# A change to a kernel

A Trainium2 kernel in raw Bass. Each change is traced through the code before it is run; then its result is given, and at the end why.

## The kernel

This version passes the check below. Parts that the changes do not touch are left out, as marked.

~~~python
from contextlib import ExitStack
import concourse.bass as bass
from concourse import mybir
F32 = mybir.dt.float32
F32R = mybir.dt.float32r
I32 = mybir.dt.int32
ALU = mybir.AluOpType
ACT = mybir.ActivationFunctionType
AX = mybir.AxisListType
P = 128
HEADS, HD = 16, 64
SCALE = 8.0
# ... lines 13 to 16 left out
SPREAD = 64
class Chain:
    def __init__(self, eng, sem):
        self.eng, self.sem, self.n = eng, sem, 0
    def put(self, instruction):
        self.n += 1
        instruction.then_inc(self.sem, 1)
    def do(self, instruction):
        self.put(instruction)
        self.eng.wait_ge(self.sem, self.n)
# ... lines 27 to 34 left out
def flamingo_block(nc, x, ctx_in, g_xattn, g_ffn, Wq, Wkv, Wo, null_kv, q_scale, k_scale,
                   ln_in_g, ln_in_b, ln_ctx_g, ln_ctx_b, ln_out_g, ln_out_b,
                   WmT, WpT, Wc1T, Wc2T, WqT, out):
    B, N, D = x.shape
# ... lines 39 to 43 left out
    INNER = HEADS * HD
    TILES = B * N // P
# ... lines 46 to 50 left out
    DK = D // P
    FULL = WmT.shape[1]
    ITER = FULL // 3
    FT = ITER // P
    FTF = FULL // P
    HID = Wc1T.shape[1]
# ... lines 57 to 60 left out
    QC = TILES // QT
    NEW_MAX = R * ITER * B
    xt = x.rearrange("b (c k p) d -> p (b c k) d", p=P, k=CT)
    ot = out.rearrange("b (c k p) d -> (b c) p k d", p=P, k=CT)
    wm_v = WmT.rearrange("(k p) f -> p k f", p=P)
    wp_v = WpT.rearrange("(j p) c -> p j c", p=P)
    es = ExitStack()
    with es:
        def sem(name):
            return es.enter_context(nc.semaphore(name))
        LO = 16512
        END = nc.sbuf_usable_end
        top = [LO]
        def place(name, shape, dt, offset=None):
            nbytes = 4
            for s in shape[1:]:
                nbytes *= s
            nbytes = (nbytes + 31) // 32 * 32
            if offset is None:
                offset = top[0]
                top[0] += nbytes
                assert top[0] <= END, (name, top[0], END)
            assert offset + nbytes <= END, name
            return nc.alloc_sbuf_tensor_at(name, shape, dt, offset=offset)
        es.enter_context(nc.sbuf_tensor("fence", [P, (END - LO) // 4 - 8], F32))
        SMALL = 1176
        ident = place("ident", [P, P], F32)
        ones_b = place("ones_b", [P, P], F32)
        small = place("small", [P, SMALL], F32)
        part_i = place("part_i", [P, 1], I32)
# ... lines 91 to 100 stand in the diff
        XN = DK * QW * 4
        xnh, xnl = [], []
        for c in range(QC):
            xnh.append(place(f"xnh{c}", [P, DK, QW], F32R))
            xnl.append(place(f"xnl{c}", [P, DK, QW], F32R))
        o_xn1 = o_xn + QC * XN
        o_a = top[0]
        AB = DK * PACK * 4
        Ah = [place(f"Ah{b}", [P, DK, PACK], F32R, o_a + 2 * AB * b) for b in range(B)]
        Al = [place(f"Al{b}", [P, DK, PACK], F32R, o_a + 2 * AB * b + AB) for b in range(B)]
        top[0] += 2 * AB * B
        o_vw = top[0]
        VWB = KT * D * 4
        VW = [place(f"VW{b}", [P, KT, 2, D], F32R, o_vw + 2 * VWB * b) for b in range(B)]
        VWh, VWl = ([VW[b][:, :, a, :] for b in range(B)] for a in range(2))
        top[0] += 2 * VWB * B
        o_wq = top[0]
        Wqh = place("Wqh", [P, DK, INNER], F32R)
        Wql = place("Wql", [P, DK, INNER], F32R)
        o_end = top[0]
        o_sq = top[0]
        sq_a = place("sq_a", [P, INNER], F32)
        z = place("z", [P, CT, D], F32)
        xf = place("xf", [P, DK, QW], F32)
        o_e = top[0]
        E = place("E", [P, 2, KT * P], F32)
        ph = place("ph", [P, KT, P], F32R)
        pl = place("pl", [P, KT, P], F32R)
        ob = place("ob", [P, 2, D], F32)
        u = place("u", [P, 2, D], F32)
        o_raw = top[0]
        wm_raw = place("wm_raw", [P, DK, ITER], F32)
        wp_raw = place("wp_raw", [P, FT, D], F32)
        o_top = top[0]
        sq = (sq_a, place("sq_b", [P, INNER], F32))
        wq_raw = place("wq_raw", [P, DK, INNER], F32, o_vw)
        Wkv_s = place("Wkv_s", [P, DK, 2 * INNER], F32, o_vw + 8192)
        wqT = place("wqT", [P, PAIRS, D], F32, o_vw + 3 * 8192)
        ksq = place("ksq", [KEYS, B, INNER], F32, o_vw + 4 * 8192)
        kn = place("kn", [KEYS, B, INNER], F32, o_a)
        cT = place("cT", [P, DK, B * J], F32, o_a + 2 * AB)
        cx = place("cx", [J, B, D], F32, o_a + 2 * AB + 2048)
        cz = place("cz", [J, B, D], F32, o_a + 2 * AB + 4096)
        KB = place("KB", [P, B, PAIRS, PAIRW], F32, o_xn1 + QC * XN - B * PAIRS * PAIRW * 4)
        assert B * PAIRS * PAIRW * 4 <= (QC - 2) * XN
        VB = place("VB", [P, PAIRS, B, PADW], F32, o_e)
        Wo_s = place("Wo_s", [P, PAIRS, D], F32, o_e + PAIRS * B * PADW * 4)
        assert o_e + PAIRS * B * PADW * 4 + PAIRS * D * 4 <= o_top
        Wmh = place("Wmh", [P, DK, ITER], F32R, o_xn)
        Wml = place("Wml", [P, DK, ITER], F32R, o_xn + DK * ITER * 4)
        assert 2 * DK * ITER * 4 <= QC * XN
        Wph = place("Wph", [P, FT, D], F32R, o_wq)
        Wpl = place("Wpl", [P, FT, D], F32R, o_wq + FT * D * 4)
        HW = FT * CW * 4
        hh_a = place("hh_a", [P, FT, CW], F32R, o_vw)
        hl_a = place("hl_a", [P, FT, CW], F32R, o_a)
        hh_b = place("hh_b", [P, FT, CW], F32R, o_a + 2 * AB)
        hl_b = place("hl_b", [P, FT, CW], F32R, o_vw + 2 * VWB)
        assert HW <= 2 * AB and HW + DK * CW * 4 <= 2 * VWB
        hh = [hh_a, hh_a, hh_b, hh_a]
        hl = [hl_a, hl_a, hl_b, hl_a]
        xch_a = place("xch_a", [P, DK, CW], F32R, o_vw + HW)
        xcl_a = place("xcl_a", [P, DK, CW], F32R, o_sq)
        xch_b = place("xch_b", [P, DK, CW], F32R, o_xn1)
        xcl_b = place("xcl_b", [P, DK, CW], F32R, o_xn1 + DK * CW * 4)
# ... lines 166 to 174 stand in the diff
        BS = (2, 3, 4)
        BT = (5, 6)
        BV = 7
        BH = (0, 1, 5, 6)
        BC = (3, 4)
        BCF = ((5, 6), (5, 6), (3, 4), (3, 4))
        def cuts(t):
            return [slice(0, P), slice(P, D)] if t == TILES - 1 else [slice(0, D)]
        def y_bank(t):
            return t % 2 if t < 6 else t - 4 if t < 8 else (2, 7)[t % 2]
        col = {}
        used = [0]
        def cols(name, n):
            col[name] = slice(used[0], used[0] + n)
            used[0] += n
            return small[:, col[name]]
        XG = [(0, 4), (4, 8), (8, 12), (12, 16)]
        RG = [(0, 4), (4, 8), (8, 12), (12, 16)]
        gates = cols("gates", 2)
        tg = cols("tg", 2)
        par = cols("par", 14)
        in_gb = par.rearrange("p (k a) -> p a k", k=DK)[:, 0:2, :]
        cx_gb = par.rearrange("p (k a) -> p a k", k=DK)[:, 2:4, :]
        sc2 = par[:, 4:6]
        nv = par[:, 6:7]
        qk = cols("qk", 1)
        st_x = cols("st_x", 6 * (TILES - CT)).rearrange("p (k s) -> p k s", k=TILES - CT)
        mv_x = cols("mv_x", 2 * (TILES - CT)).rearrange("p (k s) -> p k s", k=TILES - CT)
        vr_x = cols("vr_x", 2 * (TILES - CT)).rearrange("p (s k) -> p s k", s=2)
        rs_all = cols("rs_all", B + TILES)
# ... lines 205 to 222 left out
        plT = cols("plT", DK * B).rearrange("p (k b) -> p k b", k=DK)
        srch = cols("srch", 16)
        cmax = cols("cmax", 3)
        onec = cols("onec", 1)
        assert used[0] <= SMALL, used[0]
        g_at = [o_xn]
        def later(name, shape, dt=F32):
# ... lines 230 to 234 left out
            assert g_at[0] <= o_end, name
# ... lines 236 to 241 left out
        gwp = later("gwp", [P, D])
        grow = later("grow", [P, FULL])
        gtmp = later("gtmp", [P, FULL])
        geq = later("geq", [P, FULL])
        gidx = later("gidx", [P, FULL])
        gidx_i = later("gidx_i", [P, FULL], I32)
# ... lines 248 to 250 left out
        gr = later("gr", [HID, B, P])
# ... lines 252 to 256 left out
        gs = later("gs", [P, 32])
        gout = later("gout", [P, 2, CT, D])
        x_in = [sem(f"x_in{g}") for g in range(len(XG))]
        gate_in, wq_in, wk_in, wv_in, wo_in, wqT_in, ctx_dma, par_in, nullk_in, wm_in, wc_in = map(
            sem, ("gate_in", "wq_in", "wk_in", "wv_in", "wo_in", "wqT_in", "ctx_dma", "par_in", "nullk_in", "wm_in",
                  "wc_in"))
        y_out = [sem(f"y_out{c}") for c in range(CH)]
        y_last = sem("y_last")
        consts = sem("consts")
        zeroed = sem("zeroed")
        pool_chain, dve_chain, act_chain = sem("pool_chain"), sem("dve_chain"), sem("act_chain")
        tanh_done, g_done = sem("tanh_done"), sem("g_done")
        wq_hi, wq_lo = sem("wq_hi"), sem("wq_lo")
        nbc_ready = sem("nbc_ready")
        nbx_ready, z_ready, z_more, pe_xT, xn_full, xn_hi, xn_lo = map(
            sem, ("nbx_ready", "z_ready", "z_more", "pe_xT", "xn_full", "xn_hi", "xn_lo"))
        pe_q, squared, ss_ready, rq_max, rq_guess, rq_ready = map(
            sem, ("pe_q", "squared", "ss_ready", "rq_max", "rq_guess", "rq_ready"))
        pe_scores, scaled, exped, den_ready, normed = map(
            sem, ("pe_scores", "scaled", "exped", "den_ready", "normed"))
        pe_pT, p_hi, p_lo = sem("pe_pT"), sem("p_hi"), sem("p_lo")
        pe_vw, o_copied, o_added, u_ready, x1_ready = map(sem, ("pe_vw", "o_copied", "o_added", "u_ready", "x1_ready"))
        var_ready, rs_guess, rs_ready = sem("var_ready"), sem("rs_guess"), sem("rs_ready")
        out_in = sem("out_in")
        gb_in, qk_ready, kss_ready, kr_guess = map(sem, ("gb_in", "qk_ready", "kss_ready", "kr_guess"))
        filled, pe_par, z_first = sem("filled"), sem("pe_par"), sem("z_first")
        wm_hi, wm_lo, wp_hi, wp_lo = map(sem, ("wm_hi", "wm_lo", "wp_hi", "wp_lo"))
        zf_ready, pe_cT, xc_hi, xc_lo = map(sem, ("zf_ready", "pe_cT", "xc_hi", "xc_lo"))
        pe_h, h_hi, h_lo, pe_y, y_ready = map(sem, ("pe_h", "h_hi", "h_lo", "pe_y", "y_ready"))
        y_scaled, y_added = sem("y_scaled"), sem("y_added")
        cz_ready, pe_czT, cT_ready, pe_k, k_copied, k_squared, khat_ready = map(
            sem, ("cz_ready", "pe_czT", "cT_ready", "pe_k", "k_copied", "k_squared", "khat_ready"))
# ... lines 289 to 296 stand in the diff
        G_PE = 1 + 2 * B + 1
        G_SMALL = 2 + B + 3
        held = sem("held")
        g_out2 = [sem(f"g_out{c}") for c in range(CH)]
        SG = [(0, 6), (6, 5), (11, 5)]
        VG = [(0, 3), (3, 3), (6, 2)]
        VBK = (4, 7, 5)
        PG = [(k0, min(k0 + 4, KT)) for k0 in range(0, KT, 4)]
        AG = len(VG)
        AJ = [(b, k, g) for b in range(B) for k in range(DK) for g in range(AG)]
        A_BANK = (7, 5, 6, 4, 7, 5, 6, 4, 7, 5, 6, 4)
        VWJ = [(b, m) for b in range(B) for m in range(0, KT, 2)]
        VW_BANK = [(2, 3)[n % 2] for n in range(len(VWJ))]
        QP = [(0, 1), (2, 3), (2, 3)] + [(0, 1)] * (TILES - 3)
        KTB = ((6, 4), (0, 1))
        KBK = ((5, 6), (2, 3))
        XB = (4, 7, 0, 1, 6, 1, 1, 1)
        TURN = {1: 5, 3: 6, 5: 7}
        NORMS = {1: 1, 6: 2, 9: 3}
        def norms(t):
            return 1 if t < TILES + 2 else 2, 3 if t >= 3 else 2
        def hidden_bank(n):
            return BH[n % 2] if n < 2 * FT else BH[n % 4]
        def kb_block(b, g, s):
            return KB[HD * s:HD * s + HD, b, 4 * g:4 * g + 4, KEYS * s:KEYS * s + KEYS]
        def kt_block(b, g, half):
            return ps[half, KTB[b][g], 0:4 * KEYS].rearrange("p (i j) -> p i j", i=4)
        block = es.enter_context(nc.Block())
        def general_dve(dve):
            for c in range(CH):
                dve.wait_ge(y_out[c], 16)
            dve.wait_ge(y_last, 16)
            done, more, nov, nn = (gs[:, n:n + 1] for n in range(4))
            gp = gs[:, 8:8 + DK * B]
# ... lines 331 to 338 left out
            for t in range(TILES):
# ... lines 340 to 342 left out
                dve.tensor_copy(gx[:, :, P * t:P * t + P], ps[:, t % 2, 0:D].rearrange("p (k n) -> p k n", k=DK)).then_inc(g_z, 1)
# ... lines 344 to 351 left out
            with dve.Fori(0, 3) as s:
                at = [2]
                def do(ins):
                    at[0] += 1
                    ins.then_inc(g_sum, 1)
                    dve.wait_ge(g_sum, s * K + at[0])
                do(dve.memset(gn[:, :, :], 0.0))
                dve.memset(gs[:, 30:31], 0.0)
# ... lines 360 to 369 left out
                dve.tensor_scalar(gp, gp, 1.0 / N, None, ALU.mult).then_inc(g_small, 1)
                dve.wait_ge(g_pe, s * G_PE + 1)
                for b in range(B):
                    do(dve.tensor_scalar(gr[:, b, :], ps[0:HID, 7, b:b + 1].to_broadcast([HID, P]), 0.0, None,
                                         ALU.max))
                dve.sem_inc(g_small, 1)
                for b in range(B):
# ... lines 377 to 379 left out
                    dve.memset(gs[:, 30:31], 0.0)
                    with dve.Fori(0, FTF) as j:
# ... lines 382 to 385 left out
                        link(dve.tensor_scalar(gtmp[:, :], grow[:, :], mine, None, ALU.is_gt, ALU.add,
                                               accum_out=gs[:, 16:17]), 1)
                        link(dve.tensor_scalar(geq[:, :], grow[:, :], mine, None, ALU.is_equal), 2)
                        link(dve.scalar_tensor_tensor(gtmp[:, :], gidx[:, :], gfid[:, bass.ds(j, 1)], geq[:, :],
                                                      ALU.is_lt, ALU.mult, accum_out=gs[:, 17:18]), 3)
                        link(dve.tensor_tensor(grank[:, 0, bass.ds(j, 1)], gs[:, 16:17], gs[:, 17:18], ALU.add), 4)
                    at[0] += 4 * FTF
                    do(dve.tensor_scalar(gmask[:, 2, b, :], grank[:, 0, :], ITER - 0.5, None, ALU.is_lt))
                    dve.sem_inc(g_small, 1)
                do(dve.tensor_tensor(g_comb, g_hist, g_new, ALU.max))
                do(dve.tensor_tensor(gdiff[:, :], g_comb, g_hist, ALU.subtract))
# ... lines 397 to 405 left out
                do(dve.tensor_scalar(nov, ps[:, 7, 0:1], NEW_MAX, None, ALU.is_lt))
                do(dve.tensor_tensor(done, done, nov, ALU.max))
                while at[0] < 2 + K:
                    do(dve.memset(gs[:, 31:32], 0.0))
                dve.sem_inc(g_small, 2)
            for t in range(TILES):
                dve.wait_ge(g_pe, 3 * G_PE + t + 1)
                if t >= 2 * CT:
                    dve.wait_ge(g_out2[t // CT - 2], 16)
                dve.scalar_tensor_tensor(gout[:, t // CT % 2, t % CT, :], ps[:, t % 2, 0:D], tg[:, 1:2],
                                         resid[:, t, :], ALU.mult, ALU.add).then_inc(g_out, 1)
        @block.sync
        def _(sp):
            def x_load(g):
                t0, t1 = XG[g]
                sp.dma_start(resid[:, t0:t1, :], xt[:, t0:t1, :]).then_inc(x_in[g], 16)
            sp.dma_start(cx[:, :, :], ctx_in.rearrange("b j d -> j b d")).then_inc(ctx_dma, 16)
            x_load(0)
            for s in range(2):
                half = slice(HD * s, HD * s + HD)
                sp.dma_start(rows[4:5, half], q_scale.rearrange("(o n) -> o n", o=1)).then_inc(par_in, 16)
                sp.dma_start(rows[5:6, half], k_scale.rearrange("(o n) -> o n", o=1)).then_inc(par_in, 16)
                sp.dma_start(rows[6:7, half], null_kv[1:2, :]).then_inc(par_in, 16)
            wkv_v = Wkv.rearrange("(k p) n -> p k n", p=P)
            sp.dma_start(Wkv_s[:, :, 0:INNER], wkv_v[:, :, 0:INNER]).then_inc(wk_in, 16)
            sp.dma_start(wq_raw[:, :, :], Wq.rearrange("(k p) n -> p k n", p=P)).then_inc(wq_in, 16)
            sp.dma_start(Wkv_s[:, :, INNER:], wkv_v[:, :, INNER:]).then_inc(wv_in, 16)
            x_load(1)
            sp.dma_start(wqT[:, :, :], WqT.rearrange("(i p) n -> p i n", p=P)).then_inc(wqT_in, 16)
            sp.dma_start(Wo_s[:, :, :], Wo.rearrange("(i p) n -> p i n", p=P)).then_inc(wo_in, 16)
# ... lines 436 to 449 stand in the diff
                    sp.wait_ge(y_added, 3)
                sp.dma_start(ot[c], yo[:, c % 2, :, :]).then_inc(y_out[c], 16)
            c = CH - 1
            for k0, k1, n, done in ((0, CT - 1, 6, y_out[c]), (CT - 1, CT, 8, y_last)):
                sp.wait_ge(y_added, n)
                sp.dma_start(ot[c][:, k0:k1, :], yo[:, c % 2, k0:k1, :]).then_inc(done, 16)
            sp.wait_ge(flag_ready, 1)
            go = sp.value_load(flag[0:1, 0:1])
            with sp.If(go > 0):
                with sp.Fori(0, 3) as s:
                    with sp.Fori(0, FTF) as j:
                        sp.wait_ge(g_y, CH * (s * FTF + j) + CH)
                        sp.dma_start(gwm[:, :, :], wm_v[:, :, bass.ds(j * P, P)]).then_inc(g_w, 16)
                        sp.dma_start(gwp[:, :], WpT[bass.ds(j * P, P), :]).then_inc(g_w, 16)
                for c in range(CH):
                    sp.wait_ge(g_out, CT * c + CT)
                    sp.dma_start(ot[c], gout[:, c % 2, :, :]).then_inc(g_out2[c], 16)
                for c in range(CH):
                    sp.wait_ge(g_out2[c], 16)
            with sp.Else():
                sp.nop()
            sp.wait_ge(y_last, 16)
            for c in range(CH):
                sp.wait_ge(y_out[c], 16)
        @block.gpsimd
        def _(pool):
            do = Chain(pool, pool_chain).do
            do(pool.memset(ident[:, :], 0.0))
            pool.affine_select(out=ident[:, :], in_=ident[:, :], compare_op=ALU.not_equal, fill=1.0,
                               base=0, pattern=[[-1, P]], channel_multiplier=1).then_inc(consts, 1)
            with nc.allow_non_contiguous_dma(reason="the null key for every head"):
                for b in range(B):
                    pool.dma_start(kn[J:KEYS, b, :].rearrange("o (h d) -> o h d", h=HEADS),
                                   null_kv[0:1, :].unsqueeze(1).to_broadcast([1, HEADS, HD])).then_inc(nullk_in, 16)
# ... lines 484 to 487 left out
            def xn_low(c):
                pool.wait_ge(xn_full, DK * c + DK)
                pool.wait_ge(xn_hi, c + 1)
                pool.tensor_tensor(xnl[c][:, :, :], xf[:, :, :], xnh[c][:, :, :].bitcast(F32),
                                   ALU.subtract).then_inc(xn_lo, 1)
            def normalise(t):
                pool.wait_ge(den_ready, t + 1)
                pool.tensor_tensor(
                    E[:, t % 2, 0:PACK].rearrange("p (h j) -> p h j", h=HEADS),
                    E[:, t % 2, 0:PACK].rearrange("p (h j) -> p h j", h=HEADS),
                    rden[:, t % 2, :].unsqueeze(2).to_broadcast([P, HEADS, KEYS]),
# ... lines 499 to 507 left out
            def quarters(n):
                return [slice(n // 4 * i, n // 4 * i + n // 4) for i in range(4)]
            def wm_low(h):
                pool.wait_ge(wm_hi, h + 1)
                pool.wait_ge(pe_scores, 3 * (6 + 2 * h))
                for w in quarters(ITER):
                    pool.tensor_tensor(Wml[:, h, w], wm_raw[:, h, w], Wmh[:, h, w].bitcast(F32),
                                       ALU.subtract).then_inc(wm_lo, 1)
            def wp_low(h):
                pool.wait_ge(wp_hi, h + 1)
                for j in range(4 * h, 4 * h + 4):
                    pool.tensor_tensor(Wpl[:, j, :], wp_raw[:, j, :], Wph[:, j, :].bitcast(F32),
                                       ALU.subtract).then_inc(wp_lo, 1)
            xn_low(0)
            pool.memset(VB[:, PAIRS - 2:, :, :], 0.0).then_inc(zeroed, 1)
            xn_low(1)
            do(pool.memset(ones_b[:, :], 0.0))
            for s in range(2):
                do(pool.memset(ones_b[HD * s:HD * s + HD, HD * s:HD * s + HD], 1.0))
            pool.iota(part_i[:, :], pattern=[[0, 1]], base=0, channel_multiplier=1).then_inc(g_iota, 1)
            xn_low(2)
            xn_low(3)
            pool.wait_ge(tanh_done, 1)
            pool.wait_ge(out_in, 16 * 2)
            gx = tg[:, 0:1]
            pool.tensor_scalar(G[:, :], G[:, :], gx, None, ALU.mult).then_inc(g_done, 1)
            pool.tensor_scalar(TB[:, :], TB[:, :], gx, None, ALU.mult).then_inc(g_done, 1)
            pool.wait_ge(g_done, 2)
            pool.wait_ge(pe_vwp, len(VWJ))
            pool.memset(E[:, :, PACK:], 0.0).then_inc(zeroed, 1)
            xn_low(4)
            for t in range(TILES):
                if t in (6, 7):
                    wm_low(t - 6)
                if t == 10:
                    wp_low(0)
                    wp_low(1)
                if t in TURN:
                    xn_low(TURN[t])
                normalise(t)
# ... lines 548 to 553 stand in the diff
                    pool.tensor_tensor(yo[:, t // CT % 2, t % CT, cut], yo[:, t // CT % 2, t % CT, cut],
                                       resid[:, t, cut], ALU.add).then_inc(y_added, 1)
            pool.wait_ge(flag_ready, 1)
            go = pool.value_load(flag[0:1, 0:1])
            with pool.If(go > 0):
                pool.iota(gidx_i[:, :], pattern=[[1, FULL]], base=0, channel_multiplier=0).then_inc(g_iota, 1)
                pool.iota(gfid_i[:, :], pattern=[[P, FTF]], base=0, channel_multiplier=1).then_inc(g_iota, 1)
                pool.wait_ge(g_iota, 3)
            with pool.Else():
                pool.nop()
        @block.scalar
        def _(act):
            act.dma_start(gates[:, 0:1], g_xattn.partition_broadcast(P)).then_inc(gate_in, 16)
            act.dma_start(gates[:, 1:2], g_ffn.partition_broadcast(P)).then_inc(gate_in, 16)
            for a, src in enumerate((ln_in_g, ln_in_b, ln_ctx_g, ln_ctx_b)):
                act.dma_start(rows[a:a + 1, :], src.rearrange("(o n) -> o n", o=1)).then_inc(gb_in, 16)
            act.wait_ge(gate_in, 16 * 2)
            act.activation(tg, gates, ACT.Tanh).then_inc(tanh_done, 1)
            act.preload_act_table_set("natural_log_exp_and_others")
            chain = [0]
            def first_z(g, k0=0, k1=CT):
                act.wait_ge(nbx_ready, g + 1)
                if g:
                    act.wait_ge(pe_xT, 2)
                for t in range(CT * g + k0, CT * g + k1):
                    act.activation(z[:, t % CT, :], resid[:, t, :], ACT.Identity, scale=rs_x[:, t:t + 1],
                                   bias=nb_x[:, t:t + 1]).then_inc(z_first, 1)
            def context():
                act.wait_ge(nbc_ready, 1)
                for b in range(B):
# ... lines 584 to 609 left out
            def values(g):
# ... lines 611 to 614 left out
                for s in range(2):
                    half = slice(HD * s, HD * s + HD)
                    at = P + KEYS * s
                    act.activation(VB[half, i0:i0 + n, :, at:at + J], src[half, :, :, :], ACT.Copy).then_inc(vb_ready, 1)
            def key_blocks(b):
                act.wait_ge(zeroed, 1)
                act.wait_ge(qk_ready, 1)
                for g in range(2):
                    act.wait_ge(pe_kT, PAIRS * b + 4 * g + 4)
                    for s in range(2):
                        half = slice(HD * s, HD * s + HD)
# ... lines 626 to 666 left out
            def attention_out(s):
# ... lines 668 to 670 left out
                act.activation(ob[:, s % 2, :], ps[:, BV, D:2 * D], ACT.Copy).then_inc(o_copied, 1)
# ... lines 672 to 844 left out
            for n, bank in enumerate((0, 5, 3)):
                act.wait_ge(search_pe, 3 + n)
                act.activation(ck[:, ITER * n:ITER * n + ITER], ps[:, bank:bank + 2, :].rearrange("p b n -> p (b n)"),
                               ACT.Copy).then_inc(ck_copied, 1)
# ... lines 849 to 856 left out
            act.wait_ge(flag_ready, 1)
# ... lines 858 to 874 left out
        def _(dve):
# ... lines 876 to 929 left out
            def sum_squares(i):
                dve.wait_ge(squared, i + 1)
                dve.tensor_reduce(ss[:, HEADS * i:HEADS * i + HEADS], sq[i % 2][:, :].rearrange("p (h d) -> p h d", d=HD),
# ... lines 933 to 945 left out
            def scale_scores(t, g):
# ... lines 947 to 953 left out
                dve.tensor_tensor(
                    E[:, t % 2, KEYS * h0:KEYS * (h0 + n)].rearrange("p (h j) -> p h j", h=n),
                    ps[:, BS[g], 0:KEYS * n].rearrange("p (h j) -> p h j", h=n),
                    r.unsqueeze(2).to_broadcast([P, n, KEYS]), ALU.mult).then_inc(scaled, 1)
# ... lines 958 to 973 left out
            def add_halves(s):
                dve.wait_ge(o_copied, s + 1)
                dve.tensor_tensor(ob[:, s % 2, :], ps[:, BV, 0:D], ob[:, s % 2, :], ALU.add).then_inc(o_added, 1)
# ... lines 977 to 991 left out
            def probs_low(s, g):
# ... lines 993 to 997 left out
                dve.tensor_tensor(pl[:, k0:k1, :],
                                  ps[:, BT[n % 2], 0:P * (k1 - k0)].rearrange("p (m t) -> p m t", t=P),
                                  ph[:, k0:k1, :].bitcast(F32), ALU.subtract).then_inc(p_lo, 1)
            def xc_low(f):
                for h in range(DK):
                    dve.wait_ge(xc_hi, DK * f + h + 1)
                    dve.tensor_tensor(xcl[f][:, h, :], ps[:, BCF[f][h], :],
                                      xch[f][:, h, :].bitcast(F32), ALU.subtract).then_inc(xc_lo, 1)
            def null_values():
                dve.wait_ge(zeroed, 1 + PAIRS // 2)
                for s in range(2):
                    half = slice(HD * s, HD * s + HD)
                    at = P + KEYS * s + J
                    dve.tensor_copy(VB[half, :, :, at:at + 1].rearrange("p i b o -> p (i b) o"),
                                    nv[half, :].unsqueeze(1).to_broadcast([HD, PAIRS * B, 1])).then_inc(nullv_put, 1)
            def key_sums(b):
                dve.wait_ge(k_squared, b + 1)
                do(dve.tensor_reduce(
                    krt[:, HEADS * b:HEADS * b + HEADS], ksq[:, b, :].rearrange("p (h d) -> p h d", d=HD),
# ... lines 1017 to 1019 left out
            def scale_keys():
# ... lines 1021 to 1024 left out
                for b in range(B):
                    kv = kn[:, b, :].rearrange("p (h d) -> p h d", d=HD)
                    dve.tensor_tensor(kv, kv, krk[:, HEADS * b:HEADS * b + HEADS].unsqueeze(2).to_broadcast(
                        [KEYS, HEADS, HD]), ALU.mult).then_inc(khat_ready, 1)
            def a_low(n):
# ... lines 1030 to 1032 left out
                dve.tensor_tensor(Al[b][:, k, PAIRW * i0:PAIRW * i1], ps[:, A_BANK[n], 0:PAIRW * (i1 - i0)],
                                  Ah[b][:, k, PAIRW * i0:PAIRW * i1].bitcast(F32), ALU.subtract).then_inc(a_lo, 1)
            def values_low(n):
                b, m = VWJ[n]
                dve.wait_ge(vw_hi, n + 1)
                dve.tensor_tensor(VWl[b][:, m:m + 2, :], ps[:, VW_BANK[n], :].rearrange("p (r c) -> p r c", r=2),
                                  VWh[b][:, m:m + 2, :].bitcast(F32), ALU.subtract).then_inc(vw_lo, 1)
            def hidden_low(n):
                f, j = n // FT, n % FT
                dve.wait_ge(h_hi, n + 1)
                dve.scalar_tensor_tensor(hl[f][:, j, :], ps[:, hidden_bank(n), :], 0.0,
                                         hh[f][:, j, :].bitcast(F32), ALU.max, ALU.subtract).then_inc(h_lo, 1)
            def add_ffn(t):
# ... lines 1046 to 1049 left out
                dve.scalar_tensor_tensor(yo[:, f % 2, k, :], ps[:, y_bank(t), 0:D], tg[:, 1:2],
                                         resid[:, t, :], ALU.mult, ALU.add).then_inc(y_ready, 1)
            def partition_ids():
                pid, thr = srch[:, 3:4], srch[:, 4:5]
# ... lines 1054 to 1056 left out
                do(dve.tensor_scalar(thr, pid, SPREAD - 0.5, -float(SPREAD), ALU.is_gt, ALU.mult))
                do(dve.tensor_tensor(srch[:, 10:11], pid, thr, ALU.add))
                do(dve.tensor_scalar(pid, srch[:, 10:11], 1.0, None, ALU.add))
# ... lines 1060 to 1065 left out
            for h in range(DK):
                dve.wait_ge(wq_hi, h + 1)
                dve.tensor_tensor(Wql[:, h, :], wq_raw[:, h, :], Wqh[:, h, :].bitcast(F32),
                                  ALU.subtract).then_inc(wq_lo, 1)
# ... lines 1070 to 1162 left out
            stats(t, 2)
            variances(t)
            inverse_roots(t)
            probs_low(t - 1, 2)
            add_ffn(6)
            add_halves(t - 1)
            t += 1
            stats(t, 1)
            stats(t, 2)
            variances(t)
            inverse_roots(t)
            add_ffn(7)
            for j in range(2):
                hidden_low(2 * FT + j)
            t += 1
            stats(t, 2)
            variances(t)
            hidden_low(2 * FT + 2)
            inverse_roots(t)
            for j in range(3, 6):
                hidden_low(2 * FT + j)
            hidden_low(2 * FT + 6)
            xc_low(3)
            hidden_low(2 * FT + 7)
            add_ffn(8)
            for j in range(FT):
                hidden_low(3 * FT + j)
            bm, lo, w, pid, thr, cnt, ind, c_old, c_new, met = (srch[:, n:n + 1] for n in range(10))
            pid_0, need = srch[:, 10:11], srch[:, 11:12]
            dve.wait_ge(search_pe, 1)
# ... lines 1193 to 1201 stand in the diff
                                                         apply_absolute_value=True))
            do(dve.tensor_reduce(bm, cmax, AX.X, ALU.max))
            put(dve.tensor_scalar(lo, bm, -1.01, -1e-30, ALU.mult, ALU.add))
            do(dve.tensor_scalar(w, bm, 2.02 / SPREAD, 2e-30 / SPREAD, ALU.mult, ALU.add))
            do(dve.tensor_scalar(thr, pid, w, lo, ALU.mult, ALU.add))
            do(dve.tensor_scalar(over[:, :], ck[:, :], thr, None, ALU.is_gt, ALU.add, accum_out=cnt))
            dve.tensor_scalar(ind, cnt, ITER - 0.5, None, ALU.is_gt).then_inc(search_dve, 1)
            do(dve.tensor_scalar(bm, w, 1.0 / SPREAD, None, ALU.mult))
            dve.wait_ge(search_pe, 6)
            do(dve.tensor_scalar(lo, ps[:, BC[0], 0:1], w, lo, ALU.mult, ALU.add))
            do(dve.tensor_scalar(thr, pid_0, bm, lo, ALU.mult, ALU.add))
            put(dve.tensor_scalar(over[:, 0:ITER], ck[:, 0:ITER], thr, None, ALU.is_gt, ALU.add, accum_out=c_old))
            do(dve.tensor_scalar(over[:, ITER:FULL], ck[:, ITER:FULL], thr, None, ALU.is_gt, ALU.add, accum_out=c_new))
            do(dve.tensor_tensor(cnt, c_old, c_new, ALU.add))
            dve.tensor_scalar(ind, cnt, ITER - 0.5, None, ALU.is_gt).then_inc(search_dve, 1)
            dve.wait_ge(search_pe, 7)
            do(dve.tensor_scalar(met, ps[:, BC[0], 0:1], pid, None, ALU.is_equal))
            dve.tensor_tensor(c_new, c_new, met, ALU.mult).then_inc(search_dve, 1)
            dve.wait_ge(search_pe, 8)
            do(dve.tensor_scalar(need[0:1], ps[0:1, BC[1], 1:2], -float(FULL), float(FULL * B), ALU.mult, ALU.add))
            dve.tensor_scalar(flag[:, :], ps[0:1, BC[1], 0:1], need[0:1], -1.0, ALU.add, ALU.is_gt).then_inc(flag_ready, 1)
            dve.wait_ge(flag_ready, 1)
            go = dve.value_load(flag[0:1, 0:1])
            with dve.If(go > 0):
                general_dve(dve)
            with dve.Else():
                dve.nop()
        @block.tensor
        def _(pe):
            def three(dst, lh, ll, rh, rl, first, last):
# ... lines 1232 to 1252 left out
            def queries(i, halves=(0, 1)):
# ... lines 1254 to 1272 left out
                for n in halves:
                    for k in range(DK):
                        w = slice(512 * n, 512 * n + 512)
# ... lines 1276 to 1340 left out
            def values_times_wo(n):
# ... lines 1342 to 1349 left out
                for r in range(2):
                    lo, hi = P * (m + r), min(P * (m + r) + P, PACK)
                    pairs = [i for i in range(PAIRS) if PAIRW * i < hi and PAIRW * (i + 1) > lo]
                    for i in pairs:
                        at = P + lo - PAIRW * i
                        mm = pe.matmul(ps[:, VW_BANK[n], D * r:D * r + D], VB[:, i, b, at:at + P],
                                       Wo_s[:, i, :], start=i == pairs[0], stop=i == pairs[-1])
                mm.then_inc(pe_vwp, 1)
            def scores(t, g):
# ... lines 1359 to 1365 left out
                w = slice(KEYS * h0, KEYS * (h0 + n))
# ... lines 1367 to 1370 left out
            def attend(s, g):
# ... lines 1372 to 1378 left out
                for m in range(*PG[g]):
                    pe.matmul(ps[:, BV, :], ph[:, m, :], VW[b][:, m, :, :].rearrange("p a c -> p (a c)"),
                              start=m == 0, stop=False)
                    mm = pe.matmul(ps[:, BV, 0:D], pl[:, m, :], VWh[b][:, m, :], start=False, stop=m == KT - 1)
# ... lines 1383 to 1415 left out
            def hidden_tile(n):
# ... lines 1417 to 1430 left out
                for k in range(DK):
                    w = slice(P * j, P * j + P)
# ... lines 1433 to 1435 left out
            def project(t, halves=(0, 1)):
# ... lines 1437 to 1455 left out
                for j in range(FT // 2 * halves[0], FT // 2 * (halves[-1] + 1)):
                    if t >= 8:
                        pe.wait_ge(h_lo, FT * f + j + 1)
                    w = slice(P * k, P * k + P)
                    mm = three(ps[:, y_bank(t), 0:D], hh[f][:, j, w], hl[f][:, j, w],
# ... lines 1461 to 1529 left out
                attend(t - 1, 1)
                attend(t - 1, 2)
                if t <= TPB:
                    queries(TPB - 1 + t, (1,))
                elif n is not None:
                    hidden_tile(n + 2)
                    hidden_tile(n + 3)
                elif y is not None:
                    project(y + 1)
                if t in (8, 12, 15):
                    turn_ffn_in({8: 0, 12: 1, 15: 2}[t], t)
            t = TILES
            turn_probs(t - 1, 0)
            turn_probs(t - 1, 1)
            project(6)
            attend(t - 1, 0)
            turn_probs(t - 1, 2)
            attend(t - 1, 1)
            attend(t - 1, 2)
            project(7)
            for j in range(7):
                hidden_tile(2 * FT + j)
            turn_ffn_in(3, t)
            for j in range(7, FT):
                hidden_tile(2 * FT + j)
            project(8)
            def pooled_sums(j):
                pe.wait_ge(h_hi, 3 * FT + j + 1)
                for k in range(DK):
                    mm = pe.matmul(ps[:, BC[k], 0:CH], wp_raw[:, j, P * k:P * k + P], hs[:, j, :],
                                   start=j == 0, stop=j == FT - 1)
# ... lines 1561 to 1573 stand in the diff
                hidden_tile(3 * FT + j)
                if j >= 2:
                    pooled_sums(j - 2)
            project(9, (0,))
            pooled_sums(FT - 2)
# ... lines 1579 to 1587 stand in the diff
            project(10, (1,))
            project(11)
            project(12)
            count(0)
            project(13)
# ... lines 1593 to 1599 stand in the diff
            go = pe.value_load(flag[0:1, 0:1])
            with pe.If(go > 0):
                for t in range(TILES):
                    pe.wait_ge(g_z, 2 * t + 1)
                    for k in range(DK):
                        mm = pe.transpose(ps[:, t % 2, P * k:P * k + P], z[:, 0, P * k:P * k + P], ident[:, :])
                    mm.then_inc(g_turn, 1)
                with pe.Fori(0, 3) as s:
                    pe.wait_ge(g_small, s * G_SMALL + 1)
                    pe.sem_inc(held, 1)
                    with pe.Fori(0, FTF) as j:
                        n0 = CH * (s * FTF + j)
                        pe.wait_ge(g_w, (s * FTF + j) * 32 + 32)
                        pe.wait_ge(g_relu, n0 + CH)
                        for c in range(CH):
                            for k in range(DK):
                                mm = pe.matmul(ps[:, c, :], gwm[:, k, :], gx[:, k, CW * c:CW * c + CW],
                                               start=k == 0, stop=k == DK - 1)
                            mm.then_inc(g_h, 1)
                        for c in range(CH):
                            pe.wait_ge(g_relu, n0 + CH + c + 1)
                            pe.wait_ge(g_add, n0 + CH + c - 1)
                            for k in range(DK):
                                mm = pe.matmul(ps[:, 4 + 2 * (c % 2) + k, :], gwp[:, P * k:P * k + P], ghm[:, c, :],
                                               start=True, stop=True)
# ... lines 1625 to 1631 stand in the diff
                    for b in range(B):
# ... lines 1633 to 1639 stand in the diff
                        pe.sem_inc(held, 1)
                        for j in range(FTF):
                            mm = pe.transpose(ps[:, 6, j:j + 1], grow[0:1, P * j:P * j + P], ident[0:1, 0:1])
                        mm.then_inc(g_pe, 1)
                    pe.wait_ge(g_small, s * G_SMALL + 4 + B)
                    pe.matmul(ps[:, 7, 0:1], gones[:, :], gs[:, 3:4], start=True, stop=True).then_inc(g_pe, 1)
                pe.wait_ge(g_small, 3 * G_SMALL + 1)
                for t in range(TILES):
                    if t >= 2:
                        pe.wait_ge(g_out, t - 1)
                    for k in range(DK):
                        mm = pe.transpose(ps[:, t % 2, P * k:P * k + P], gx[:, k, P * t:P * t + P], ident[:, :])
                    mm.then_inc(g_pe, 1)
            with pe.Else():
                pe.nop()
_INS = ["x", "ctx_1024", "g_xattn", "g_ffn", "L0_xattn_Wq", "L0_xattn_Wkv", "L0_xattn_Wo", "L0_xattn_null_kv",
        "L0_xattn_q_scale", "L0_xattn_k_scale", "L0_xattn_ln_in_g", "L0_xattn_ln_in_b", "L0_xattn_ln_ctx_g",
        "L0_xattn_ln_ctx_b", "L0_xattn_ln_out_g", "L0_xattn_ln_out_b", "L0_ffn_Wm", "L0_ffn_Wp", "L0_ffn_Wc1",
        "L0_ffn_Wc2"]
def kernel(**inputs):
    import numpy as _np
    import concourse.bacc as _bacc
    from concourse import mybir as _mybir
    from concourse.bass_utils import run_bass_kernel_spmd as _run
    nc = _bacc.Bacc("TRN2", target_bir_lowering=False, num_devices=1)
    arrays, args = {}, []
    for name in _INS:
        a = _np.asarray(inputs[name])
        if name.startswith("L0_ffn_"):
            a = a.T
# ... lines 1670 to 1680 left out
~~~

## The check

Each version is built for the chip and then run in the instruction-level simulator with its race detector on. The run must end, and the outputs must be finite and agree with the reference within bounds. A version can fail by a data race, a semaphore race, a deadlock, NaN or inf, wrong values, a read of memory that it has not written, or a refusal by the build. The simulator fills memory that was never written with NaN and refuses most reads of bytes that still belong to an earlier tile.

## Change 1, to the kernel above

~~~diff
--- before.py
+++ after.py
@@ -91,10 +91,10 @@
         flag = place("flag", [1, 1], I32)
         G = place("G", [P, D], F32)
         TB = place("TB", [P, D], F32)
-        w_c1 = place("w_c1", [P, DK, HID], F32)
+        w_c1 = place("w_c1", [P, DK, 2 * HID], F32)
         o_rows = top[0]
-        rT = place("rT", [HID, P], F32)
-        pooled = place("pooled", [B, D], F32)
+        r_hi = place("r_hi", [P, P], F32R)
+        r_lo = place("r_lo", [P, P], F32R)
         rows = place("rows", [7, D], F32, o_rows)
         resid = place("resid", [P, TILES, D], F32)
         o_xn = top[0]
@@ -166,9 +166,10 @@
         xch = [xch_a, xch_a, xch_a, xch_b]
         xcl = [xcl_a, xcl_a, xcl_a, xcl_b]
         yo = place("yo", [P, 2, CT, D], F32, o_raw)
-        w_c2 = place("w_c2", [HID, FULL], F32, o_e)
+        w_c2 = place("w_c2", [P, FULL], F32, o_e)
+        w_split = place("w_split", [P, FULL], F32R, o_e + FULL * 4)
         over = place("over", [P, FULL], F32, o_e + FULL * 4)
-        assert 2 * FULL * 4 <= o_raw - o_e
+        assert 2 * HID == P and 2 * FULL * 4 <= o_raw - o_e
         ck = place("ck", [P, FULL], F32, o_xn1)
         assert FULL * 4 <= QC * XN
         ps = es.enter_context(nc.psum_tensor("ps", [P, 8, 512], F32))
@@ -289,8 +290,8 @@
         pe_kT, kb_put, pe_a, a_hi, a_lo = map(sem, ("pe_kT", "kb_put", "pe_a", "a_hi", "a_lo"))
         pe_v, vb_ready, nullv_put, pe_vwp, vw_hi, vw_lo = map(
             sem, ("pe_v", "vb_ready", "nullv_put", "pe_vwp", "vw_hi", "vw_lo"))
-        search_pe, search_dve, ck_copied, flag_ready = map(
-            sem, ("search_pe", "search_dve", "ck_copied", "flag_ready"))
+        search_pe, search_dve, ck_copied, flag_ready, wc_cut = map(
+            sem, ("search_pe", "search_dve", "ck_copied", "flag_ready", "wc_cut"))
         g_w, g_h, g_relu, g_y, g_add, g_small, g_pe, g_copy, g_iota, g_out, g_sum, g_z, g_turn = map(
             sem, ("g_w", "g_h", "g_relu", "g_y", "g_add", "g_small", "g_pe", "g_copy", "g_iota", "g_out", "g_sum",
                   "g_z", "g_turn"))
@@ -436,14 +437,17 @@
             with nc.allow_non_contiguous_dma(reason="rows of parameters"):
                 sp.dma_start(G[:, :], ln_out_g.partition_broadcast(P)).then_inc(out_in, 16)
                 sp.dma_start(TB[:, :], ln_out_b.partition_broadcast(P)).then_inc(out_in, 16)
-                sp.dma_start(w_c1[:, :, :], Wc1T.rearrange("(k p) h -> p k h", p=P)).then_inc(wc_in, 16)
+                for a in range(2):
+                    sp.dma_start(w_c1[:, :, HID * a:HID * a + HID],
+                                 Wc1T.rearrange("(k p) h -> p k h", p=P)).then_inc(wc_in, 16)
             x_load(2)
             x_load(3)
             sp.wait_ge(pe_vwp, len(VWJ))
             sp.dma_start(wp_raw[:, :, :], wp_v[:, 0:FT, :]).then_inc(wm_in, 16)
             sp.dma_start(wm_raw[:, :, :], wm_v[:, :, 0:ITER]).then_inc(wm_in, 16)
             sp.wait_ge(pe_vw, TILES)
-            sp.dma_start(w_c2[:, :], Wc2T).then_inc(wc_in, 16)
+            for a in range(2):
+                sp.dma_start(w_c2[HID * a:HID * a + HID, :], Wc2T).then_inc(wc_in, 16)
             for c in range(CH - 1):
                 sp.wait_ge(y_ready, min(CT * c + CT, 9))
                 if c == 2:
@@ -548,6 +552,14 @@
                 add_attention(t - 2)
             for t in range(TILES, TILES + 2):
                 add_attention(t - 2)
+            pool.wait_ge(wc_in, 16 * 4)
+            thirds = [slice(ITER * n, ITER * n + ITER) for n in range(3)]
+            for w in thirds:
+                do(pool.tensor_copy(w_split[:, w], w_c2[:, w]))
+            for w in thirds:
+                pool.tensor_tensor(w_split[HID:, w], w_c2[HID:, w], w_split[HID:, w].bitcast(F32),
+                                   ALU.subtract).then_inc(wc_cut, 1)
+            pool.wait_ge(wc_cut, 3)
             for t in range(9, TILES):
                 for n, cut in enumerate(cuts(t)):
                     pool.wait_ge(y_scaled, t - 8 + n)
@@ -1193,9 +1205,14 @@
             dve.tensor_reduce(plT[:, :, :], ps[:, BC[0]:BC[0] + DK, 0:CH].rearrange("p k (b c) -> p k b c", b=B), AX.X,
                               ALU.add).then_inc(search_dve, 1)
             dve.wait_ge(search_pe, 2)
-            for b in range(B):
-                dve.tensor_scalar(rT[:, HD * b:HD * b + HD], ps[0:HID, BC[1], b:b + 1].to_broadcast([HID, HD]),
-                                  1.0 / N, 0.0, ALU.mult, ALU.max).then_inc(search_dve, 1)
+            r = srch[:, 12:12 + B]
+            r_wide = r.unsqueeze(2).to_broadcast([P, B, SPREAD])
+            do(dve.tensor_scalar(r, ps[:, BC[1], 0:B], 1.0 / N, 0.0, ALU.mult, ALU.max))
+            dve.tensor_copy(r_hi[:, :].rearrange("p (b h) -> p b h", b=B), r_wide).then_inc(search_dve, 1)
+            dve.wait_ge(search_dve, 2)
+            dve.tensor_tensor(r_lo[:, :].rearrange("p (b h) -> p b h", b=B), r_wide,
+                              r_hi[:, :].bitcast(F32).rearrange("p (b h) -> p b h", b=B),
+                              ALU.subtract).then_inc(search_dve, 1)
             for n in range(3):
                 dve.wait_ge(ck_copied, n + 1)
                 (put if n < 2 else do)(dve.tensor_reduce(cmax[:, n:n + 1], ck[:, ITER * n:ITER * n + ITER], AX.X, ALU.max,
@@ -1561,13 +1578,16 @@
                 if j == FT - 1:
                     mm.then_inc(search_pe, 1)
             def candidates():
-                pe.wait_ge(search_dve, 1 + B)
+                pe.wait_ge(search_dve, 3)
+                pe.wait_ge(wc_cut, 3)
                 for j, bank in enumerate((0, 1, 5, 6, 3, 4)):
-                    mm = pe.matmul(ps[:, bank, :], rT[:, :], w_c2[:, 512 * j:512 * j + 512], start=True, stop=True)
+                    w = slice(512 * j, 512 * j + 512)
+                    pe.matmul(ps[:, bank, :], r_hi[:, :], w_split[:, w], start=True, stop=False)
+                    mm = pe.matmul(ps[:, bank, :], r_lo[:, :], w_split[:, w], start=False, stop=True)
                     if j % 2:
                         mm.then_inc(search_pe, 1)
             def count(n):
-                pe.wait_ge(search_dve, 2 + B + n)
+                pe.wait_ge(search_dve, 4 + n)
                 pe.wait_ge(ck_copied, 3)
                 pe.matmul(ps[:, BC[0], 0:1], ones_b[:, :], srch[:, 6:7], start=True, stop=True).then_inc(search_pe, 1)
             for j in range(FT):
@@ -1579,9 +1599,9 @@
             pooled_sums(FT - 1)
             project(9, (1,))
             pe.wait_ge(search_dve, 1)
-            pe.wait_ge(wc_in, 32)
+            pe.wait_ge(wc_in, 16 * 4)
             for k in range(DK):
-                mm = pe.matmul(ps[0:HID, BC[1], 0:B], w_c1[:, k, :], plT[:, k, :], start=k == 0, stop=k == DK - 1)
+                mm = pe.matmul(ps[:, BC[1], 0:B], w_c1[:, k, :], plT[:, k, :], start=k == 0, stop=k == DK - 1)
             mm.then_inc(search_pe, 1)
             project(10, (0,))
             candidates()
@@ -1593,7 +1613,7 @@
             project(14)
             count(1)
             project(15, (0,))
-            pe.wait_ge(search_dve, 4 + B)
+            pe.wait_ge(search_dve, 6)
             pe.matmul(ps[0:1, BC[1], 0:2], onec[:, :], srch[:, 8:10], start=True, stop=True).then_inc(search_pe, 1)
             project(15, (1,))
             pe.wait_ge(flag_ready, 1)
@@ -1625,7 +1645,7 @@
                             mm.then_inc(g_y, 1)
                     pe.wait_ge(g_small, s * G_SMALL + 2)
                     for k in range(DK):
-                        mm = pe.matmul(ps[0:HID, 7, 0:B], w_c1[:, k, :], gs[:, 8 + B * k:8 + B * k + B],
+                        mm = pe.matmul(ps[0:HID, 7, 0:B], w_c1[:, k, 0:HID], gs[:, 8 + B * k:8 + B * k + B],
                                        start=k == 0, stop=k == DK - 1)
                     mm.then_inc(g_pe, 1)
                     pe.wait_ge(g_small, s * G_SMALL + 3)
@@ -1633,7 +1653,7 @@
                         if b:
                             pe.wait_ge(g_small, s * G_SMALL + 3 + b)
                         for j in range(6):
-                            mm = pe.matmul(ps[:, j, :], gr[:, b, :], w_c2[:, 512 * j:512 * j + 512],
+                            mm = pe.matmul(ps[:, j, :], gr[:, b, :], w_c2[0:HID, 512 * j:512 * j + 512],
                                            start=True, stop=True)
                         mm.then_inc(g_pe, 1)
                         pe.wait_ge(g_copy, s * B + b + 1)
~~~

### Trace

1. The hunks in order.
 - Layout: w_c1 goes from [P,DK,HID] to [P,DK,2*HID]. rT and pooled give way to r_hi and r_lo, both [P,P] F32R. rows stays at o_rows.
 - w_c2 becomes [P,FULL]. The new w_split is F32R at o_e + FULL*4, the same offset as over. The assert gains 2*HID == P.
 - New semaphore wc_cut.
 - sync: w_c1 and w_c2 are each loaded by two DMAs, so wc_in totals 64.
 - gpsimd: three copies into w_split and three subtracts on rows HID:, between the last add_attention and the y_added loop.
 - vector: r goes to srch[:, 12:12+B], then r_hi and r_lo.
 - tensor: candidates uses two F32R matmuls per bank. Waits become search_dve 3, 4+n and 6, and wc_in 64. The w_c1 matmul writes all 128 partitions of bank BC[1]=4.
 - General path: slices 0:HID of w_c1 and w_c2.

2. Sizes. The six 512-column pieces give FULL=3072 and ITER=1024. HID=64 follows from the assert, and DK=2 gives D=256. The old rT tile of HD*b blocks inside P columns gives B=2. w_c1 grows from 512 to 1024 bytes per partition. rT (512) plus pooled (1024) becomes r_hi (512) plus r_lo (512). The net is zero, so resid and everything after keep their offsets. rows needs D*4 = 1024 bytes, exactly r_hi plus r_lo, so it does not run into resid. Any use of rT or pooled in omitted lines cannot be seen; the printed uses of rT are all replaced.

3. Room at o_e. 2*FULL*4 = 24576 was already asserted against o_raw - o_e and the expression is unchanged. KT is not printed; the slices m:m+2 suggest an even value, and KT=10 gives E 10240, ph 5120, pl 5120, ob 2048, u 2048, total 24576. w_c2 would cover E and the start of ph; w_split would cover the rest of ph, pl, ob and u.

4. Are ph and pl finished when Pool writes w_split? Pool waits `pool.wait_ge(wc_in, 16 * 4)`. The total is exactly two w_c1 DMAs plus two w_c2 DMAs, so 64 means all four have landed. The w_c2 DMAs are issued after `sp.wait_ge(pe_vw, TILES)`. The names and the old load place that count at the last attend, whose matmuls read ph and pl. The wait therefore also covers partitions 64..127 of the bytes w_c2 newly takes. The increment itself is omitted.

5. Are ob and u finished? add_halves writes ob on Vector, u_ready follows, and Pool's add_attention(TILES-1) precedes the new block in program order. Its body is omitted. If it consumes u after u_ready, Pool's later write of the same partitions follows it in program order, and the third copy, the piece of w_split over ob and u, is issued only after the `do` waits of the first two; the Trainium skill says each Pool core takes its own 16 partitions and moves on to the next instruction after its share of the previous one. A core therefore overwrites only its own partitions, after reading them; that alone is no wait on completion, and here the `do` of the first copy supplies one before the copy that reaches u. Whether another engine reads u later is not visible, so this remains the least certain point.

6. Inside the Pool block, `do(pool.tensor_copy(w_split[:, w], w_c2[:, w]))` waits for completion each time. The subtract reads w_split[HID:] and writes it in place at equal addresses, element for element. All operands are in SBUF starting at partition 64. Rows 0..63 hold the rounded weights and rows 64..127 hold the remainder of the duplicate copy. wc_cut reaches 3 from Pool alone, so a wait for 3 has one way to be met.

7. over against w_split: Vector writes over after its loop of `dve.wait_ge(ck_copied, n + 1)` to n=2. Scalar's third copy waits search_pe 5, which is the increment on the last matmul of candidates, and candidates had waited wc_cut 3. All Pool writes and PE reads of w_split therefore precede over.

8. Counts on search_dve: plT makes 1, r_hi 2, r_lo 3, first ind 4, second ind 5, c_new 6. With B=2 the old waits 1+B, 2+B+n and 4+B were 3, 4 and 5, and 6: equal to the new ones. The own-engine wait for 2 cannot be met early, since only r_hi makes the second increment and r_lo is issued after it. r is closed by `do` before r_hi reads it.

9. search_pe: pooled sums 1, w_c1 product 2, candidates 3 to 5, count(0) 6, count(1) 7, final 8. Only the second matmul of odd pieces increments, so Vector and Scalar waits keep their numbers. Does r_hi's matmul escape the signal? The skill says matmuls complete in program order, so the r_lo increment covers it.

10. PSUM. Bank 4 takes the wider w_c1 product after `pe.wait_ge(search_dve, 1)`, when Vector has finished reducing banks 3 and 4. Vector reads ps[:, 4, 0:B] after search_pe 2, and candidates overwrites bank 4 only after search_dve 3, later than that read. For each piece r_hi uses start=True and r_lo start=False on the same 512 columns; no other group opens in that bank in between. All 128 partitions of bank 4 that the vector op reads are written, so no stale data enters r.

11. Does the arithmetic hold? The duplicated w_c1 columns make r equal in partitions h and 64+h. r_hi contracts with weights hi plus lo, r_lo likewise, so the sum is the four cross products, near full fp32. Columns 64*b to 64*b+63 carry batch b as rT did. srch columns 12 and 13 are outside 0..11 used by the printed search. If tensor_copy into F32R did not round, the remainder would be zero and only candidate precision would drop; xnl already shows Pool writing F32R.

12. Can wc_cut create a cycle? Pool needs the last attention output and the four DMAs. sync issues w_c2 before any y_ready wait. PE has finished every attend before hidden_tile(2*FT) and long before candidates. Pool's y_scaled waits come after wc_cut, so wc_cut waits on nothing that waits on candidates.

13. r_hi over rows: the parameter rows are consumed through pe_par near the start, whereas r_hi comes after search_pe 2. The general path takes rows 0:HID with gr, so the doubled tiles keep the old shapes; rows 0..63 of w_c2 are never modified.

14. Weighing: counts, lifetimes and banks close on the printed lines. The riskiest new access is Pool's write of w_split over ph, pl, ob and u; the wait on wc_in 64 after pe_vw TILES closes ph and pl, and Pool's `do` waits behind add_attention are expected to close u. A pass is forecast; a race on ob or u in omitted lines would be the likeliest exception.

Verdict before the run: it passes the check (chance of passing: 79 in 100).

### Result

The version passed the check.

## Why change 1 passed

A near version failed with a data race:

~~~text
RaceCondition: Serialization hazard (Pool instruction with Q7 core 0 reading SBUF partitions 64-79 then Pool instruction with Q7 core 4 reading SBUF partitions 64-79): the earlier instruction is Pool instruction #111 and engine Pool is only synchronized with Pool instructions through #110 when the current instruction issues; two Q7 cores both reading, or both writing, the same 16 SBUF partitions at the same time can corrupt data and hang the Pool engine (seen on trn2 hardware). Make the Pool engine wait for the earlier instruction's completion before it issues the current one.
Earlier instruction:
[cut]
~~~

From that version to this one:

~~~diff
--- before.py
+++ after.py
@@ -554,9 +554,11 @@
                 add_attention(t - 2)
             pool.wait_ge(wc_in, 16 * 4)
-            for n in range(3):
-                w = slice(ITER * n, ITER * n + ITER)
+            thirds = [slice(ITER * n, ITER * n + ITER) for n in range(3)]
+            for w in thirds:
                 do(pool.tensor_copy(w_split[:, w], w_c2[:, w]))
+            for w in thirds:
                 pool.tensor_tensor(w_split[HID:, w], w_c2[HID:, w], w_split[HID:, w].bitcast(F32),
                                    ALU.subtract).then_inc(wc_cut, 1)
+            pool.wait_ge(wc_cut, 3)
             for t in range(9, TILES):
                 for n, cut in enumerate(cuts(t)):
~~~

The easiest place to break is Pool's core map. A copy such as `do(pool.tensor_copy(w_split[:, w], w_c2[:, w]))` starts at partition 0, so core 4 handles partitions 64-79. The subtract on `w_split[HID:, w]` and `w_c2[HID:, w]` starts at 64, so there core 0 handles 64-79. The rule, from the message, is that two Q7 cores must not both read, or both write, the same 16 partitions at once, so Pool must wait for the earlier instruction.

In the near version each third ran copy, then subtract, and the next copy issued with nothing waiting for the subtract. The message has core 0 earlier and core 4 later on 64-79, which fits a subtract followed by an instruction starting at 0, likely the next copy.

Here all three copies come first, each closed by `do`, so the third is complete before the first subtract. The three subtracts share one start, hence one map. `pool.wait_ge(wc_cut, 3)` then holds back the `yo` additions, which start at 0 again. The near version lacked that wait too; what removing it alone would do is not run.

On a chip. No chip run of this version is shown, and a pass in the simulator leaves that open.

The trace in hindsight. The forecast was right, but no step tests the core map where the near version broke. Step 6 comes nearest, with `do` completing each copy; it never asks what follows the subtracts, and Pool's own `pool.wait_ge(wc_cut, 3)` is not examined.

Step 5 is false for the subtracts: "A core therefore overwrites only its own partitions". With operands starting at 64, core 0 writes 64-79, which core 4 wrote in the copy; `do` is what orders the two.

The byte sums, 64 for `wc_in`, and the `search_dve` and `search_pe` counts recount correctly. Steps 4, 5 and 13 rest on left-out lines, and step 3 on a guessed KT. The pass settles, for the simulator, the doubts over `ob` and `u`.

To carry over. When consecutive Pool instructions touch shared partitions from different start partitions, work out which Q7 core handles each group of 16, and find a completion wait at every change of start, including after the last one.
